# A change to a kernel

A Trainium2 kernel in raw Bass. Each change is traced through the code before it is run; then its result is given, and at the end why.

## The inputs

From the reference program:

~~~python
kernel_name = 'mk_adj_preln_d1_adj_r2_463647'
_drawn_inputs = setup_inputs
def setup_inputs(seed: int=0):
    np.random.seed(seed)
    _w = jnp.asarray
    def _rec_inputs():
        import jax
        import jax.numpy as jnp
        _gk = jax.random.key(seed)
        x = 7.22e-05 + 1 * jax.random.normal(jax.random.fold_in(_gk, 1), (64, 128, 256), jnp.float32)
        _w = (1.0 + jnp.arange(128, dtype=jnp.float32)) ** (-0.5)
        _w = _w / _w.mean()
        _pij = jnp.clip(0.03125 * _w[:, None] * _w[None, :], 0.0, 1.0)
        _a = jax.random.uniform(jax.random.fold_in(_gk, 2), (128, 128)) < _pij
        adj = _a.astype(jnp.int32)
        return (x, adj)
    x, adj = _rec_inputs()
    def _L0_gnn_setup():
        import jax, jax.numpy as jnp
        import numpy as np
        LEAKY_ALPHA = 0.01
        NEG_INF = -1000000000.0
        LN_EPS = 1e-05
        def _gat_heads(x, adj, W, a):
            O = W.shape[-1]
            Wh = jnp.einsum('bnf,hfo->bhno', x, W)
            f1 = jnp.einsum('bhno,ho->bhn', Wh, a[:, :O])
            f2 = jnp.einsum('bhno,ho->bhn', Wh, a[:, O:])
            e = f1[:, :, :, None] + f2[:, :, None, :]
            e = jnp.where(e > 0, e, LEAKY_ALPHA * e)
            e = jnp.where(adj[None, None] > 0, e, NEG_INF)
            attn = jax.nn.softmax(e, axis=-1)
            return jnp.einsum('bhnm,bhmo->bhno', attn, Wh)
        key = jax.random.key(seed)
        ks = jax.random.split(key, 10)
        B, N, F_in, F_hid, H, F_out, D_ff = (8, 1024, 256, 256, 4, 256, 256)
        s = 0.05
        return {'enc_inputs': jax.random.normal(ks[0], (B, N, F_in), jnp.float32), 'adj': jax.random.randint(ks[1], (N, N), 0, 2, jnp.int32), 'W_heads': jax.random.normal(ks[2], (H, F_in, F_hid), jnp.float32) * s, 'a_heads': jax.random.normal(ks[3], (H, 2 * F_hid), jnp.float32) * s, 'W_out': jax.random.normal(ks[4], (H * F_hid, F_out), jnp.float32) * s, 'a_out': jax.random.normal(ks[5], (2 * F_out,), jnp.float32) * s, 'w1': jax.random.normal(ks[6], (F_out, D_ff), jnp.float32) * s, 'b1': jnp.zeros((D_ff,), jnp.float32), 'w2': jax.random.normal(ks[7], (D_ff, F_out), jnp.float32) * s, 'b2': jnp.zeros((F_out,), jnp.float32), 'ln_gamma': jnp.ones((F_out,), jnp.float32), 'ln_beta': jnp.zeros((F_out,), jnp.float32)}
    _L0_gnn_all = _L0_gnn_setup()
    _L0_gnn_in = {k: v for k, v in _L0_gnn_all.items() if k in ('W_heads', 'a_heads', 'W_out', 'a_out', 'w1', 'b1', 'w2', 'b2', 'ln_gamma', 'ln_beta')}
    del _L0_gnn_all
    return {'x': x, 'adj': adj, 'L0_gnn_W_heads': _L0_gnn_in['W_heads'], 'L0_gnn_a_heads': _L0_gnn_in['a_heads'], 'L0_gnn_W_out': _L0_gnn_in['W_out'], 'L0_gnn_a_out': _L0_gnn_in['a_out'], 'L0_gnn_w1': _L0_gnn_in['w1'], 'L0_gnn_b1': _L0_gnn_in['b1'], 'L0_gnn_w2': _L0_gnn_in['w2'], 'L0_gnn_b2': _L0_gnn_in['b2'], 'L0_gnn_ln_gamma': _L0_gnn_in['ln_gamma'], 'L0_gnn_ln_beta': _L0_gnn_in['ln_beta']}
def setup_inputs(seed=0):
    import zlib
    import numpy as np
    out = dict(_drawn_inputs(seed))
    spreads = {'L0_gnn_b1': (0.0, 0.1),
     'L0_gnn_b2': (0.0, 0.1),
     'L0_gnn_ln_gamma': (1.0, 0.2),
     'L0_gnn_ln_beta': (0.0, 0.1)}
    factors = {}
    for name, (base, spread) in spreads.items():
        noise = np.random.default_rng([zlib.crc32(name.encode()), seed]).standard_normal(out[name].shape)
        drawn = base * np.exp(spread * noise) if base else spread * noise
        out[name] = jnp.asarray(drawn.astype(out[name].dtype))
    for name, factor in factors.items():
        out[name] = (out[name] * factor).astype(out[name].dtype)
    return out
~~~

## The kernel

This version passes the check below. Parts that the changes do not touch are left out, as marked.

~~~python
from contextlib import ExitStack
import concourse.bass as bass
from concourse import mybir
F32 = mybir.dt.float32
F32R = mybir.dt.float32r
I32 = mybir.dt.int32
ALU = mybir.AluOpType
ACT = mybir.ActivationFunctionType
AX_X = mybir.AxisListType.X
BIG = float(2.0 ** 100)
ALPHA = 0.01
EPS = 1e-5
def gat_block(nc, x, adj, W_heads, a_heads, W_out, a_out, w1, b1, w2, b2, gamma, beta, out):
    B, N, F = x.shape
    H, _, O = W_heads.shape
    P = 128
    assert N == P and F == O == 2 * P and H == 4
    PAIRS = B // 2
    KC = F // P
    HC = H * O // P
    WC = H * O + 2 * H
    G = 3
    GW = WC // G
    F1, F2 = H * O, H * O + H
    WO = O + 2
# ... lines 26 to 28 left out
    with ExitStack() as ctx:
        def sb(name, shape, dt=F32):
            return ctx.enter_context(nc.sbuf_tensor(name, [P] + shape, dt))
        def ps(name, banks):
            return ctx.enter_context(nc.psum_tensor(name, [P, banks, 512], F32))
        def sem(name):
            return ctx.enter_context(nc.semaphore(name))
# ... lines 36 to 52 left out
        ttr_out = sb("ttr_out", [O])
        b1_col = sb("b1_col", [KC])
        b2_b = sb("b2_b", [O])
        gamma_b = sb("gamma_b", [O])
# ... lines 57 to 102 left out
        oT_lo = sb("oT_lo", [KC, 2 * N], F32R)
        ff = sb("ff", [KC, 2 * N])
        ff_hi = sb("ff_hi", [KC, 2 * N], F32R)
        ff_lo = sb("ff_lo", [KC, 2 * N], F32R)
        y2 = sb("y2", [2, O])
        stats2 = sb("stats2", [2, 6])
# ... lines 109 to 122 left out
        ffn_ps = ps("ffn_ps", 1)
        at_v = at_ps[:, :, :].rearrange("p k c -> p (k c)")
        sc_v = sc_ps[:, :, :].rearrange("p k (h b m) -> p (k h) b m", h=2, b=2)
        sc_bank0, sc_bank1 = sc_ps[:, 0, :], sc_ps[:, 1, :]
        mix, ffn = mix_ps[:, 0, :], ffn_ps[:, 0, :]
        hT_bank = wh_ps[:, 0, :]
        def halves(bank):
            return bank.rearrange("p (a c) -> p a c", a=2)
# ... lines 131 to 149 left out
        w12_lo_set = sem("w12_lo_set")
# ... lines 151 to 207 left out
        oT_hi_set = sem("oT_hi_set")
        oT_lo_set = sem("oT_lo_set")
        ff1_done = sem("ff1_done")
        ff_set = sem("ff_set")
        ff_hi_set = sem("ff_hi_set")
        ff_lo_set = sem("ff_lo_set")
        ff2_done = sem("ff2_done")
        y2_set = sem("y2_set")
# ... lines 216 to 226 left out
        def exists(p):
            return 0 <= p < PAIRS if isinstance(p, int) else True
        def later(p, first):
            return p >= first if isinstance(p, int) else True
        def count(per_pair, p, k):
            return p * per_pair + k
        def loaded(p, par):
            return (p - par) * 8 + 16
        FIRST, LAST = 4, PAIRS - 3
        UNROLL = 2
        LOOPED = (LAST + 1 - FIRST) // UNROLL * UNROLL
        def periods(eng, period):
            for i in range(FIRST):
                period(i, i % 2)
            with eng.Fori(0, LOOPED // UNROLL) as it:
                for i in range(FIRST, FIRST + UNROLL):
                    period(it * UNROLL + i, i % 2)
            for i in range(FIRST + LOOPED, PAIRS + 3):
                period(i, i % 2)
        block = ctx.enter_context(nc.Block())
        @block.sync
        def _(sp):
# ... lines 249 to 257 left out
            sp.dma_start(w12_raw[:, 1, :, :], w2.rearrange("(c p) o -> p c o", p=P)).then_inc(w12_in, 16)
            sp.dma_start(b1_col[:, :], b1.rearrange("(c p) -> p c", p=P), allow_slow_non_contiguous=True).then_inc(rows_in, 16)
            for row, src in ((b2_b, b2), (gamma_b, gamma), (beta_b, beta)):
                sp.dma_start(row[:, :], src.rearrange("(u c) -> u c", u=1).to_broadcast([P, O])).then_inc(rows_in, 16)
            def period(i, par):
                if exists(i + 1):
                    p = i + 1
                    if later(p, 2):
                        sp.wait_ge(hn_set, count(1, p - 2, 1))
                    sp.dma_start(x_sb[:, 1 - par, :, :], x_pairs[p]).then_inc(x_in[1 - par], 16)
                if exists(i - 2):
                    p = i - 2
                    if later(p, 2):
                        sp.wait_ge(xrb_set, count(1, p - 2, 1))
                    sp.dma_start(xr[:, par, :, :], x_pairs[p]).then_inc(xr_in[par], 16)
                if exists(i - 3):
                    p = i - 3
                    sp.wait_ge(out_set, count(1, p, 1))
                    sp.dma_start(out_pairs[p], out_sb[:, :, :]).then_inc(stored, 16)
# ... lines 277 to 279 left out
        def _(pe):
            def product(dst, w_hi, w_lo, m_hi, m_lo, hi_ready=None, lo_ready=None):
                n = len(w_hi)
                for c in range(n):
                    pe.matmul(dst, w_hi[c], m_hi[c], start=(c == 0), stop=False)
                    pe.matmul(dst, w_hi[c], m_lo[c], start=False, stop=False)
                if lo_ready is not None:
                    lo_ready()
                for c in range(n):
                    last = pe.matmul(dst, w_lo[c], m_hi[c], start=False, stop=(c == n - 1))
                return last
            def transpose_h(p):
                pe.wait_ge(hn_set, count(1, p, 1))
                if later(p, 1):
                    pe.wait_ge(wh_set, count(6, p - 1, 5))
                for k in range(KC):
                    for b in range(2):
                        last = pe.transpose(hT_bank[:, (k * 2 + b) * N:(k * 2 + b + 1) * N],
                                            hn[:, b, k * P:(k + 1) * P], ident[:, :])
                last.then_inc(hT_done, 1)
# ... lines 300 to 314 left out
            def rows_of_f2(p):
                pe.wait_ge(f2_cols_set, count(1, p, 1))
                if later(p, 1):
                    pe.wait_ge(probT_set, count(2, p - 1, 1))
                for b in range(2):
                    last = pe.matmul(sc_bank0[:, b * N:(b + 1) * N], f2_cols[:, b, :], ident_r[:, :],
                                     start=True, stop=True)
                last.then_inc(f2_rows_done, 1)
            def spread_f2(p):
                pe.wait_ge(f2_rows_set, count(1, p, 1))
                if later(p, 1):
                    pe.wait_ge(probT_set, count(2, p - 1, 2))
                if isinstance(p, int) and p == 0:
                    pe.wait_ge(head_rows_set, 2)
                for h in range(H):
                    last = pe.matmul(sc_ps[:, h // 2, (h % 2) * 2 * N:(h % 2 + 1) * 2 * N], head_rows[:, h, :],
                                     f2_rows[:, :], start=True, stop=True)
                last.then_inc(f2_bcast_done, 1)
            def transpose_prob(p, b):
                pe.wait_ge(prob_set, count(2, p, b + 1))
                if b == 0 and later(p, 1):
                    pe.wait_ge(g_rows_set, count(1, p - 1, 1))
                pe.wait_ge(masked_set, count(2, p, 2))
                for h in range(H):
                    last = pe.transpose(sc_ps[:, b, h * N:(h + 1) * N], prob[:, b, h, :], ident[:, :])
                last.then_inc(probT_done, 1)
            def attend(p, b, par):
                pe.wait_ge(probT_set, count(2, p, b + 1))
                pe.wait_ge(wh_set, count(6, p, 6))
                if b == 1 or later(p, 1):
                    pe.wait_ge(y1_set, count(2, p, b))
                for c in range(HC):
                    last = pe.matmul(at_v[:, c * N:(c + 1) * N], wh[:, par, b, c * P:(c + 1) * P],
                                     probT[:, b, c // 2, :], start=True, stop=True)
                last.then_inc(at_done, 1)
            def project_out(p, b):
                pe.wait_ge(hc_hi_set, count(2, p, b + 1))
                if isinstance(p, int) and p == 0 and b == 0:
                    pe.wait_ge(wo_hi_set, 1)
                    pe.wait_ge(wo_lo_set, 1)
                if b == 0 and later(p, 1):
                    pe.wait_ge(probT2_set, count(1, p - 1, 1))
                if b == 1:
                    pe.wait_ge(wh2_set, count(2, p, 1))
                product(mix[:, 0:WO],
                        [hc_hi[:, b, c, :] for c in range(HC)], [hc_lo[:, b, c, :] for c in range(HC)],
                        [wo_hi[:, c, :] for c in range(HC)], [wo_lo[:, c, :] for c in range(HC)],
                        lo_ready=lambda: pe.wait_ge(hc_lo_set, count(2, p, b + 1))).then_inc(wo_done, 1)
            def rows_of_g(p):
                pe.wait_ge(g_cols_set, count(1, p, 1))
                if not isinstance(p, int) or p + 1 < PAIRS:
                    pe.wait_ge(masked_set, count(2, p + 1, 2))
                for b in range(2):
                    last = pe.matmul(sc_bank0[:, b * N:(b + 1) * N], g_cols[:, b, :], ident_r[:, :],
                                     start=True, stop=True)
                last.then_inc(g_rows_done, 1)
            def spread_g(p):
                pe.wait_ge(g_rows_set, count(1, p, 1))
                pe.wait_ge(wh2_set, count(2, p, 2))
                pe.matmul(mix[:, 0:2 * N], one_head_rows[:, :], g_rows[:, :],
                          start=True, stop=True).then_inc(g_bcast_done, 1)
            def transpose_prob2(p):
                pe.wait_ge(exp2_set, count(1, p, 1))
                pe.wait_ge(masked2_set, count(1, p, 1))
                for b in range(2):
                    last = pe.transpose(mix[:, b * N:(b + 1) * N], prob2[:, b, :], ident[:, :])
                last.then_inc(probT2_done, 1)
            def attend2(p):
                pe.wait_ge(probT2_set, count(1, p, 1))
                if later(p, 1):
                    pe.wait_ge(y2_set, count(1, p - 1, 1))
                for b in range(2):
                    last = pe.matmul(ffn[:, b * O:(b + 1) * O], probT2[:, b, :], wh2[:, b, 0:O],
                                     start=True, stop=True)
                last.then_inc(at2_done, 1)
            def transpose_o(p):
                pe.wait_ge(o2_set, count(1, p, 1))
                for k in range(KC):
                    for b in range(2):
                        last = pe.transpose(ffn[:, (k * 2 + b) * N:(k * 2 + b + 1) * N],
                                            o2[:, b, k * P:(k + 1) * P], ident[:, :])
                last.then_inc(oT_done, 1)
            def feed_forward1(p):
                pe.wait_ge(oT_hi_set, count(1, p, 1))
                pe.wait_ge(oT_lo_set, count(1, p, 1))
                if isinstance(p, int) and p == 0:
                    pe.wait_ge(w12_hi_set, 1)
                    pe.wait_ge(w12_lo_set, 1)
                for c in range(KC):
                    cols = slice(c * P, (c + 1) * P)
                    last = product(ffn[:, c * 2 * N:(c + 1) * 2 * N],
                                   [w12_hi[:, 0, k, cols] for k in range(KC)], [w12_lo[:, 0, k, cols] for k in range(KC)],
                                   [oT_hi[:, k, :] for k in range(KC)], [oT_lo[:, k, :] for k in range(KC)])
                last.then_inc(ff1_done, 1)
            def feed_forward2(p):
                pe.wait_ge(ff_hi_set, count(1, p, 1))
                pe.wait_ge(ff_lo_set, count(1, p, 1))
                for b in range(2):
                    t = slice(b * N, (b + 1) * N)
                    last = product(ffn[:, b * O:(b + 1) * O],
                                   [ff_hi[:, c, t] for c in range(KC)], [ff_lo[:, c, t] for c in range(KC)],
                                   [w12_hi[:, 1, c, :] for c in range(KC)], [w12_lo[:, 1, c, :] for c in range(KC)])
                last.then_inc(ff2_done, 1)
            pe.wait_ge(ident_set, 1)
            transpose_h(0)
            pe.wait_ge(ident_r_set, 1)
            def period(i, par):
                N_, A, B_, C = exists(i + 1), exists(i), exists(i - 1), exists(i - 2)
                if A:
                    project(i, 0, 0)
                if C:
                    spread_g(i - 2)
                if A:
                    project(i, 0, 1)
                if B_:
                    transpose_prob(i - 1, 0)
                if A:
                    project(i, 0, 2)
                if B_:
                    transpose_prob(i - 1, 1)
                    attend(i - 1, 0, 1 - par)
                if C:
                    transpose_prob2(i - 2)
                if A:
                    project(i, 1, 0)
                    project(i, 1, 1)
                if C:
                    attend2(i - 2)
                if A:
                    project(i, 1, 2)
                if N_:
                    transpose_h(i + 1)
                if B_:
                    attend(i - 1, 1, 1 - par)
                if A:
                    rows_of_f2(i)
                if C:
                    transpose_o(i - 2)
                if B_:
                    project_out(i - 1, 0)
                if A:
                    spread_f2(i)
                if C:
                    feed_forward1(i - 2)
                if B_:
                    project_out(i - 1, 1)
                if C:
                    feed_forward2(i - 2)
                if B_:
                    rows_of_g(i - 1)
            periods(pe, period)
        @block.scalar
        def _(act):
            def h_hi(p):
                act.wait_ge(hT_done, count(1, p, 1))
                if later(p, 1):
                    act.wait_ge(wh_done, count(6, p - 1, 6))
                act.activation(hT_hi[:, :, :].rearrange("p k t -> p (k t)"), hT_bank, ACT.Relu).then_inc(hT_hi_set, 1)
            def normalize1(p, par):
                act.wait_ge(nbias1_set, count(1, p, 1))
                if later(p, 1):
                    act.wait_ge(hT_done, count(1, p - 1, 1))
                for b in range(2):
                    last = act.activation(hn[:, b, :], x_sb[:, par, b, :], ACT.Identity,
                                          bias=nbias1[:, b:b + 1], scale=rstd1[:, b:b + 1])
                last.then_inc(hn_set, 1)
            def normalize2(p):
                act.wait_ge(nbias2_set, count(1, p, 1))
                if later(p, 1):
                    act.wait_ge(yg_set, count(1, p - 1, 1))
                for b in range(2):
                    last = act.activation(yn[:, b, :], y2[:, b, :], ACT.Identity,
                                          bias=nbias2[:, b:b + 1], scale=rstd2[:, b:b + 1])
                last.then_inc(yn_set, 1)
            normalize1(0, 0)
            act.wait_ge(wh_in, 16 * (KC + 1))
            for g in range(G):
                if g == 1:
                    h_hi(0)
                if g == G - 1:
                    act.wait_ge(wa_set, 2 * H * KC)
                c = slice(g * GW, (g + 1) * GW)
                act.copy(wh_hi[:, :, c], wh_raw[:, :, c]).then_inc(wh_hi_set, 1)
            def copy_projection(p, b, g, par):
                act.wait_ge(wh_done, count(6, p, 3 * b + g + 1))
                if later(p, 2) and b == 0 and g == 0:
                    act.wait_ge(at_done, count(2, p - 2, 2))
                act.copy(wh[:, par, b, g * GW:(g + 1) * GW], wh_ps[:, (3 * b + g) % 2, 0:GW]).then_inc(wh_set, 1)
            def softmax_exp(p, b, heads):
                if heads[0] == 0:
                    act.wait_ge(nshift_set, count(2, p, b + 1))
                    act.wait_ge(leaky_set, count(2, p, b + 1))
                    if later(p, 1):
                        act.wait_ge(probT_done, count(2, p - 1, b + 1))
                for h in heads:
                    last = act.activation(prob[:, b, h, :], masked[:, b, h, :], ACT.Exp,
                                          bias=nshift[:, b, h:h + 1], accum_out=psum_row[:, b, h:h + 1])
                if heads[-1] == H - 1:
                    last.then_inc(exp_set, 1)
            def softmax_exp2(p):
                act.wait_ge(nshift2_set, count(1, p, 1))
                act.wait_ge(leaky2_set, count(1, p, 1))
                if later(p, 1):
                    act.wait_ge(probT2_done, count(1, p - 1, 1))
                for b in range(2):
                    last = act.activation(prob2[:, b, :], masked2[:, b, :], ACT.Exp,
                                          bias=nshift2[:, b:b + 1], accum_out=psum_row2[:, b:b + 1])
                last.then_inc(exp2_set, 1)
            def copy_probT(p, b):
                act.wait_ge(probT_done, count(2, p, b + 1))
                if later(p, 1):
                    act.wait_ge(at_done, count(2, p - 1, b + 1))
                act.copy(probT[:, b, :, :].rearrange("p h m -> p (h m)"), sc_ps[:, b, :]).then_inc(probT_set, 1)
            def copy_probT2(p):
                act.wait_ge(probT2_done, count(1, p, 1))
                if later(p, 1):
                    act.wait_ge(at2_done, count(1, p - 1, 1))
                act.copy(probT2[:, :, :].rearrange("p b m -> p (b m)"), mix[:, 0:2 * N]).then_inc(probT2_set, 1)
            def elu_exp(p, b):
                act.wait_ge(at_done, count(2, p, b + 1))
                if later(p, 1):
                    act.wait_ge(y1_set, count(2, p - 1, b + 1))
                act.activation(e1[:, b, :], at_v, ACT.Exp).then_inc(e1_set, 1)
            def hc_hi_part(p, b):
                act.wait_ge(y1_set, count(2, p, b + 1))
                if later(p, 1):
                    act.wait_ge(wo_done, count(2, p - 1, b + 1))
                act.copy(hc_hi[:, b, :, :].rearrange("p c n -> p (c n)"), y1[:, b, :]).then_inc(hc_hi_set, 1)
            def elu_exp2(p):
                act.wait_ge(at2_done, count(1, p, 1))
                act.wait_ge(pinv2_set, count(1, p, 1))
                for b in range(2):
                    last = act.activation(e2[:, b, :], ffn[:, b * O:(b + 1) * O], ACT.Exp, scale=pinv2[:, b:b + 1])
                last.then_inc(e2_set, 1)
            def copy_f2_rows(p):
                act.wait_ge(f2_rows_done, count(1, p, 1))
                if later(p, 1):
                    act.wait_ge(f2_bcast_done, count(1, p - 1, 1))
                act.copy(f2_rows[:, :], sc_bank0[:, 0:2 * N]).then_inc(f2_rows_set, 1)
            def copy_g_rows(p):
                act.wait_ge(g_rows_done, count(1, p, 1))
                if later(p, 1):
                    act.wait_ge(g_bcast_done, count(1, p - 1, 1))
                act.copy(g_rows[:, :], sc_bank0[:, 0:2 * N]).then_inc(g_rows_set, 1)
            def copy_projection2(p, b):
                act.wait_ge(wo_done, count(2, p, b + 1))
                if later(p, 1):
                    act.wait_ge(at2_done, count(1, p - 1, 1))
                act.copy(wh2[:, b, :], mix[:, 0:WO]).then_inc(wh2_set, 1)
            def oT_hi_part(p):
                act.wait_ge(oT_done, count(1, p, 1))
                if later(p, 1):
                    act.wait_ge(ff1_done, count(1, p - 1, 1))
                act.copy(oT_hi[:, :, :].rearrange("p k t -> p (k t)"), ffn).then_inc(oT_hi_set, 1)
            def ff_relu(p):
                act.wait_ge(ff1_done, count(1, p, 1))
                if isinstance(p, int) and p == 0:
                    act.wait_ge(rows_in, 64)
                if later(p, 1):
                    act.wait_ge(ff_lo_set, count(1, p - 1, 1))
                for c in range(KC):
                    last = act.activation(ff[:, c, :], ffn[:, c * 2 * N:(c + 1) * 2 * N], ACT.Relu,
                                          bias=b1_col[:, c:c + 1])
                last.then_inc(ff_set, 1)
                act.wait_ge(ff_set, count(1, p, 1))
                if later(p, 1):
                    act.wait_ge(ff2_done, count(1, p - 1, 1))
                act.copy(ff_hi[:, :, :].rearrange("p c t -> p (c t)"),
                         ff[:, :, :].rearrange("p c t -> p (c t)")).then_inc(ff_hi_set, 1)
            def period(i, par):
                N_, A, B_, C, D = (exists(i + 1), exists(i), exists(i - 1), exists(i - 2), exists(i - 3))
                if A:
                    copy_projection(i, 0, 0, par)
                    copy_projection(i, 0, 1, par)
                if B_:
                    copy_probT(i - 1, 0)
                if A:
                    copy_projection(i, 0, 2, par)
                if B_:
                    copy_probT(i - 1, 1)
                if C:
                    softmax_exp2(i - 2)
                if B_:
                    elu_exp(i - 1, 0)
                if C:
                    copy_probT2(i - 2)
                if A:
                    copy_projection(i, 1, 0, par)
                if N_:
                    normalize1(i + 1, 1 - par)
                if A:
                    copy_projection(i, 1, 1, par)
                if C:
                    elu_exp2(i - 2)
                if A:
                    copy_projection(i, 1, 2, par)
                if B_:
                    hc_hi_part(i - 1, 0)
                if N_:
                    h_hi(i + 1)
                if B_:
                    elu_exp(i - 1, 1)
                if A:
                    copy_f2_rows(i)
                if C:
                    oT_hi_part(i - 2)
                if D:
                    normalize2(i - 3)
                if B_:
                    copy_projection2(i - 1, 0)
                    hc_hi_part(i - 1, 1)
                if C:
                    ff_relu(i - 2)
                if A:
                    softmax_exp(i, 0, (0, 1))
                if B_:
                    copy_projection2(i - 1, 1)
                if A:
                    softmax_exp(i, 0, (2, 3))
                if B_:
                    copy_g_rows(i - 1)
                if A:
                    softmax_exp(i, 1, (0, 1, 2, 3))
                if isinstance(i, int) and i == 0:
                    act.wait_ge(wo_in, 32)
                    act.wait_ge(woa_set, 2 * HC)
                    act.copy(wo_hi[:, :, :], wo_raw[:, :, :]).then_inc(wo_hi_set, 1)
                    act.wait_ge(w12_in, 32)
                    act.copy(w12_hi[:, :, :, :], w12_raw[:, :, :, :]).then_inc(w12_hi_set, 1)
            periods(act, period)
        @block.vector
        def _(dve):
            def statistics1(p, par):
                dve.wait_ge(x_in[par], loaded(p, par))
                for b in range(2):
                    last = dve.bn_stats(stats1[:, b, :], x_sb[:, par, b, :])
                last.then_inc(stats1_set, 1)
            def aggregate1():
                for b in range(2):
                    last = dve.bn_aggr(mv1[:, b, :], stats1[:, b, :])
                last.then_inc(mv1_set, 1)
            def h_lo(p):
                dve.wait_ge(hT_hi_set, count(1, p, 1))
                dve.scalar_tensor_tensor(hT_lo[:, :, :].rearrange("p k t -> p (k t)"), hT_bank, 0.0,
                                         hT_hi[:, :, :].rearrange("p k t -> p (k t)").bitcast(F32),
                                         ALU.max, ALU.subtract).then_inc(hT_lo_set, 1)
            def split_f2(p, par):
                dve.wait_ge(wh_set, count(6, p, 6))
                if later(p, 1):
                    dve.wait_ge(f2_rows_done, count(1, p - 1, 1))
                f2 = wh[:, par, :, F2:F2 + H]
                dve.tensor_copy(f2_cols[:, :, 0:H], f2).then_inc(f2_hi_set, 1)
                dve.wait_ge(f2_hi_set, count(1, p, 1))
                dve.tensor_tensor(f2_cols[:, :, H:2 * H], f2, f2_cols[:, :, 0:H].bitcast(F32),
                                  ALU.subtract).then_inc(f2_cols_set, 1)
            def mask_f2(p, b):
                dve.wait_ge(f2_bcast_done, count(1, p, 1))
                if later(p, 1):
                    dve.wait_ge(exp_set, count(2, p - 1, b + 1))
                dve.tensor_tensor(masked[:, b, :, :], sc_v[:, :, b, :],
                                  mask[:, :].rearrange("p (h m) -> p h m", h=1).to_broadcast([P, H, N]),
                                  ALU.add).then_inc(masked_set, 1)
            def max_f2(p, b):
                dve.wait_ge(masked_set, count(2, p, b + 1))
                dve.tensor_reduce(nmax_f2[:, b, :], masked[:, b, :, :], AX_X, ALU.max,
                                  negate=True).then_inc(nmax_f2_set, 1)
            def shift(p, b, par):
                dve.wait_ge(nmax_f2_set, count(2, p, b + 1))
                dve.tensor_tensor(nmax_s[:, b, :], nmax_f2[:, b, :], wh[:, par, b, F1:F1 + H],
                                  ALU.subtract).then_inc(nmax_s_set, 1)
                dve.wait_ge(nmax_s_set, count(2, p, b + 1))
                dve.scalar_tensor_tensor(nshift[:, b, :], nmax_s[:, b, :], ALPHA, nmax_s[:, b, :],
                                         ALU.mult, ALU.min).then_inc(nshift_set, 1)
            def leaky(p, b):
                dve.wait_ge(score_set, count(2, p, b + 1))
                s = score[:, b, :, :].rearrange("p h m -> p (h m)")
                dve.scalar_tensor_tensor(masked[:, b, :, :].rearrange("p h m -> p (h m)"), s, ALPHA, s,
                                         ALU.mult, ALU.max).then_inc(leaky_set, 1)
            def invert_sums(p, b):
                dve.wait_ge(exp_set, count(2, p, b + 1))
                dve.reciprocal(pinv[:, b, :], psum_row[:, b, :]).then_inc(pinv_set, 1)
            def clip_exp(p, b):
                dve.wait_ge(e1_set, count(2, p, b + 1))
                dve.tensor_scalar(e1[:, b, :], e1[:, b, :], 1.0, -1.0, ALU.min, ALU.add).then_inc(e1m_set, 1)
            def elu(p, b):
                dve.wait_ge(e1m_set, count(2, p, b + 1))
                dve.tensor_tensor(y1[:, b, :], at_v, e1[:, b, :], ALU.max).then_inc(y1_set, 1)
            def hc_lo_part(p, b):
                dve.wait_ge(hc_hi_set, count(2, p, b + 1))
                if later(p, 1):
                    dve.wait_ge(wo_done, count(2, p - 1, b + 1))
                dve.tensor_tensor(hc_lo[:, b, :, :].rearrange("p c n -> p (c n)"), y1[:, b, :],
                                  hc_hi[:, b, :, :].rearrange("p c n -> p (c n)").bitcast(F32),
                                  ALU.subtract).then_inc(hc_lo_set, 1)
            def split_g(p):
                dve.wait_ge(wh2_set, count(2, p, 2))
                if later(p, 1):
                    dve.wait_ge(g_rows_done, count(1, p - 1, 1))
                f2 = wh2[:, :, O + 1:O + 2]
                dve.tensor_copy(g_cols[:, :, 0:1], f2).then_inc(g_hi_set, 1)
                dve.wait_ge(g_hi_set, count(1, p, 1))
                dve.tensor_tensor(g_cols[:, :, 1:2], f2, g_cols[:, :, 0:1].bitcast(F32),
                                  ALU.subtract).then_inc(g_cols_set, 1)
            def scores2(p):
                dve.wait_ge(g_bcast_done, count(1, p, 1))
# ... lines 720 to 727 left out
                dve.tensor_tensor(nmax_s2[:, :], nmax_f22[:, :], wh2[:, :, O],
                                  ALU.subtract).then_inc(nmax_s2_set, 1)
                dve.wait_ge(nmax_s2_set, count(1, p, 1))
                dve.scalar_tensor_tensor(nshift2[:, :], nmax_s2[:, :], ALPHA, nmax_s2[:, :],
                                         ALU.mult, ALU.min).then_inc(nshift2_set, 1)
            def leaky2(p):
                dve.wait_ge(score2_set, count(1, p, 1))
                s = score2[:, :, :].rearrange("p b m -> p (b m)")
                dve.scalar_tensor_tensor(masked2[:, :, :].rearrange("p b m -> p (b m)"), s, ALPHA, s,
                                         ALU.mult, ALU.max).then_inc(leaky2_set, 1)
            def invert_sums2(p):
                dve.wait_ge(exp2_set, count(1, p, 1))
                dve.reciprocal(pinv2[:, :], psum_row2[:, :]).then_inc(pinv2_set, 1)
            def elu2(p):
                dve.wait_ge(e2_set, count(1, p, 1))
                e = e2[:, :, :].rearrange("p b o -> p (b o)")
                dve.tensor_scalar(e, e, 1.0, -1.0, ALU.min, ALU.add).then_inc(e2m_set, 1)
                dve.wait_ge(e2m_set, count(1, p, 1))
                if later(p, 1):
                    dve.wait_ge(o2b_set, count(1, p - 1, 1))
                    dve.wait_ge(oT_done, count(1, p - 1, 1))
                for b in range(2):
                    last = dve.scalar_tensor_tensor(o2[:, b, :], ffn[:, b * O:(b + 1) * O], pinv2[:, b:b + 1],
                                                    e2[:, b, :], ALU.mult, ALU.max)
                last.then_inc(o2_set, 1)
            def oT_lo_part(p):
                dve.wait_ge(oT_hi_set, count(1, p, 1))
                dve.tensor_tensor(oT_lo[:, :, :].rearrange("p k t -> p (k t)"), ffn,
                                  oT_hi[:, :, :].rearrange("p k t -> p (k t)").bitcast(F32),
                                  ALU.subtract).then_inc(oT_lo_set, 1)
            def add_residual(p):
                dve.wait_ge(ff2_done, count(1, p, 1))
                dve.wait_ge(o2b_set, count(1, p, 1))
                dve.tensor_tensor(y2[:, :, :].rearrange("p b o -> p (b o)"), ffn,
                                  o2b[:, :, :].rearrange("p b o -> p (b o)"), ALU.add).then_inc(y2_set, 1)
            def statistics2(p):
                dve.wait_ge(y2_set, count(1, p, 1))
                for b in range(2):
                    last = dve.bn_stats(stats2[:, b, :], y2[:, b, :])
                last.then_inc(stats2_set, 1)
            def aggregate2():
                for b in range(2):
                    last = dve.bn_aggr(mv2[:, b, :], stats2[:, b, :])
                last.then_inc(mv2_set, 1)
            def project_a(dst, weights, a_row):
                return dve.tensor_tensor_reduce(ttr_out[:, :], weights, a_row, 1.0, 0.0, ALU.mult, ALU.add, dst)
# ... lines 774 to 780 left out
            for k in range(KC):
                for h in range(H):
                    for half, col in ((0, F1), (1, F2)):
# ... lines 784 to 787 left out
                        n += 1
            h_lo(0)
            for g in range(G):
                c = slice(g * GW, (g + 1) * GW)
# ... lines 792 to 794 left out
                dve.tensor_tensor(wh_lo[:, :, c], wh_raw[:, :, c], wh_hi[:, :, c].bitcast(F32),
                                  ALU.subtract).then_inc(wh_lo_set, 1)
            dve.wait_ge(adj_in, 16)
            dve.tensor_scalar(mask[:, :], adj_sb[:, :], 0, -BIG, ALU.is_le, ALU.mult).then_inc(mask_set, 1)
            for h in range(H):
                last = dve.tensor_tensor(head_rows[:, h, :], ident[:, h:h + 1].to_broadcast([P, P]),
                                         ident[:, H + h:H + h + 1].to_broadcast([P, P]), ALU.add)
            last.then_inc(head_rows_set, 1)
            dve.tensor_tensor(one_head_rows[:, :], ident[:, 0:1].to_broadcast([P, P]),
                              ident[:, 1:2].to_broadcast([P, P]), ALU.add).then_inc(head_rows_set, 1)
            dve.wait_ge(mask_set, 1)
            dve.wait_ge(cols_zero, 2)
            def prepare_layer2():
                dve.wait_ge(wo_in, 32)
                n = 0
                for c in range(HC):
                    for half in range(2):
                        if n:
                            dve.wait_ge(woa_set, n)
                        project_a(wo_raw[:, c, O + half:O + half + 1], wo_raw[:, c, 0:O],
                                  a_out_b[:, half * O:(half + 1) * O]).then_inc(woa_set, 1)
                        n += 1
                dve.wait_ge(woa_set, n)
                dve.wait_ge(wo_hi_set, 1)
                dve.tensor_tensor(wo_lo[:, :, :], wo_raw[:, :, :], wo_hi[:, :, :].bitcast(F32),
                                  ALU.subtract).then_inc(wo_lo_set, 1)
                dve.wait_ge(w12_hi_set, 1)
                dve.tensor_tensor(w12_lo[:, :, :, :].rearrange("p a k o -> p (a k o)"),
                                  w12_raw[:, :, :, :].rearrange("p a k o -> p (a k o)"),
                                  w12_hi[:, :, :, :].rearrange("p a k o -> p (a k o)").bitcast(F32),
                                  ALU.subtract).then_inc(w12_lo_set, 1)
            def period(i, par):
                N_, A, B_, C, D = (exists(i + 1), exists(i), exists(i - 1), exists(i - 2), exists(i - 3))
                if B_:
                    invert_sums(i - 1, 1)
                if C:
                    scores2(i - 2)
                if D:
                    add_residual(i - 3)
                if C:
                    leaky2(i - 2)
                if D:
                    statistics2(i - 3)
                if N_:
                    statistics1(i + 1, 1 - par)
                if D:
                    dve.wait_ge(stats2_set, count(1, i - 3, 1))
                if N_:
                    dve.wait_ge(stats1_set, count(1, i + 1, 1))
                if C:
                    invert_sums2(i - 2)
                if N_:
                    aggregate1()
                if D:
                    aggregate2()
                if B_:
                    clip_exp(i - 1, 0)
                    elu(i - 1, 0)
                if C:
                    elu2(i - 2)
                if A:
                    split_f2(i, par)
                if B_:
                    hc_lo_part(i - 1, 0)
                if N_:
                    h_lo(i + 1)
                if B_:
                    clip_exp(i - 1, 1)
                    elu(i - 1, 1)
                if C:
                    oT_lo_part(i - 2)
                if A:
                    mask_f2(i, 0)
                    mask_f2(i, 1)
                if B_:
                    hc_lo_part(i - 1, 1)
                if A:
                    max_f2(i, 0)
                    shift(i, 0, par)
                    leaky(i, 0)
                    max_f2(i, 1)
                    shift(i, 1, par)
                if B_:
                    split_g(i - 1)
                if A:
                    leaky(i, 1)
                    invert_sums(i, 0)
                if isinstance(i, int) and i == 0:
                    prepare_layer2()
            periods(dve, period)
        @block.gpsimd
        def _(pool):
            def scale_and_bias(mv, veps, nmean, r, nbias, mv_set, veps_set, rstd_set, nbias_set, p):
                pool.wait_ge(mv_set, count(1, p, 1))
                pool.tensor_tensor(nmean[:, :], mv[:, :, 0], neg_one[:, :], ALU.mult)
                pool.tensor_tensor(veps[:, :], mv[:, :, 1], eps_row[:, :], ALU.add).then_inc(veps_set, 1)
                pool.wait_ge(veps_set, count(1, p, 1))
                pool.tensor_tensor(r[:, :], veps[:, :], neg_half[:, :], ALU.pow).then_inc(rstd_set, 1)
                pool.wait_ge(rstd_set, count(1, p, 1))
                pool.tensor_tensor(nbias[:, :], nmean[:, :], r[:, :], ALU.mult).then_inc(nbias_set, 1)
            def ff_lo_part(p):
                pool.wait_ge(ff_hi_set, count(1, p, 1))
                if later(p, 1):
                    pool.wait_ge(ff2_done, count(1, p - 1, 1))
                pool.tensor_tensor(ff_lo[:, :, :].rearrange("p c t -> p (c t)"),
                                   ff[:, :, :].rearrange("p c t -> p (c t)"),
                                   ff_hi[:, :, :].rearrange("p c t -> p (c t)").bitcast(F32),
                                   ALU.subtract).then_inc(ff_lo_set, 1)
            def normalize_prob(p, b):
                pool.wait_ge(pinv_set, count(2, p, b + 1))
                pool.tensor_tensor(prob[:, b, :, :], prob[:, b, :, :],
                                   pinv[:, b, :].rearrange("p (h m) -> p h m", m=1).to_broadcast([P, H, N]),
                                   ALU.mult).then_inc(prob_set, 1)
            def add_f1(p, b, par):
                pool.wait_ge(masked_set, count(2, p, b + 1))
                pool.tensor_tensor(score[:, b, :, :], masked[:, b, :, :],
                                   wh[:, par, b, F1:F1 + H].rearrange("p (h m) -> p h m", m=1).to_broadcast([P, H, N]),
                                   ALU.add).then_inc(score_set, 1)
            def add_f1_layer2(p):
                pool.wait_ge(masked2_set, count(1, p, 1))
                pool.tensor_tensor(score2[:, :, :], masked2[:, :, :], wh2[:, :, O:O + 1].to_broadcast([P, 2, N]),
                                   ALU.add).then_inc(score2_set, 1)
            def add_b2(p):
                pool.wait_ge(o2_set, count(1, p, 1))
                if later(p, 1):
                    pool.wait_ge(y2_set, count(1, p - 1, 1))
                pool.tensor_tensor(o2b[:, :, :], o2[:, :, :],
                                   b2_b[:, :].rearrange("p (b o) -> p b o", b=1).to_broadcast([P, 2, O]),
                                   ALU.add).then_inc(o2b_set, 1)
            def add_beta(p, par):
                pool.wait_ge(xr_in[par], loaded(p, par))
                pool.tensor_tensor(xrb[:, :, :], xr[:, par, :, :],
                                   beta_b[:, :].rearrange("p (b o) -> p b o", b=1).to_broadcast([P, 2, O]),
                                   ALU.add).then_inc(xrb_set, 1)
            def finish(p):
                pool.wait_ge(yn_set, count(1, p, 1))
                pool.tensor_tensor(yg[:, :, :], yn[:, :, :],
                                   gamma_b[:, :].rearrange("p (b o) -> p b o", b=1).to_broadcast([P, 2, O]),
                                   ALU.mult).then_inc(yg_set, 1)
                pool.wait_ge(yg_set, count(1, p, 1))
                pool.wait_ge(xrb_set, count(1, p, 1))
                if later(p, 1):
                    pool.wait_ge(stored, count(16, p - 1, 16))
                pool.tensor_tensor(out_sb[:, :, :], yg[:, :, :], xrb[:, :, :], ALU.add).then_inc(out_set, 1)
            pool.memset(neg_half[:, :], -0.5).then_inc(neg_set, 1)
            pool.memset(eps_row[:, :], EPS).then_inc(neg_set, 1)
            pool.memset(neg_one[:, :], -1.0).then_inc(neg_set, 1)
            pool.memset(ident[:, :], 0.0).then_inc(ident_zero, 1)
            pool.wait_ge(ident_zero, 1)
            pool.affine_select(out=ident[:, :], in_=ident[:, :], compare_op=ALU.not_equal, fill=1.0, base=0,
                               pattern=[[-1, P]], channel_multiplier=1).then_inc(ident_set, 1)
            pool.wait_ge(neg_set, 3)
            scale_and_bias(mv1, veps1, nmean1, rstd1, nbias1, mv1_set, veps1_set, rstd1_set, nbias1_set, 0)
            pool.memset(f2_cols[:, :, :].bitcast(F32), 0.0).then_inc(cols_zero, 1)
            pool.memset(g_cols[:, :, :].bitcast(F32), 0.0).then_inc(cols_zero, 1)
            pool.wait_ge(rows_in, 64)
            def period(i, par):
                N_, A, B_, C, D = (exists(i + 1), exists(i), exists(i - 1), exists(i - 2), exists(i - 3))
                if B_:
                    normalize_prob(i - 1, 1)
                if C:
                    add_f1_layer2(i - 2)
                if N_:
                    scale_and_bias(mv1, veps1, nmean1, rstd1, nbias1, mv1_set, veps1_set, rstd1_set, nbias1_set, i + 1)
                if D:
                    scale_and_bias(mv2, veps2, nmean2, rstd2, nbias2, mv2_set, veps2_set, rstd2_set, nbias2_set, i - 3)
                    add_beta(i - 3, 1 - par)
                if C:
                    add_b2(i - 2)
                if D:
                    finish(i - 3)
                if A:
                    add_f1(i, 0, par)
                if C:
                    ff_lo_part(i - 2)
                if A:
                    add_f1(i, 1, par)
                    normalize_prob(i, 0)
            periods(pool, period)
_INS = ['x', 'adj', 'L0_gnn_W_heads', 'L0_gnn_a_heads', 'L0_gnn_W_out', 'L0_gnn_a_out', 'L0_gnn_w1', 'L0_gnn_b1',
        'L0_gnn_w2', 'L0_gnn_b2', 'L0_gnn_ln_gamma', 'L0_gnn_ln_beta']
def kernel(**inputs):
# ... lines 977 to 981 left out
    for name in _INS:
        a = np.ascontiguousarray(inputs[name])
        arrays[f"in_{name}"] = a
        args.append(nc.dram_tensor(f"in_{name}", a.shape, mybir.dt.from_np(a.dtype), kind="ExternalInput").ap())
    out = nc.dram_tensor("out_0", inputs['x'].shape, F32, kind="ExternalOutput").ap()
# ... lines 987 to 990 left out
~~~

## The check

Each version is built for the chip and then run in the instruction-level simulator with its race detector on. The run must end, and the outputs must be finite and agree with the reference within bounds. A version can fail by a data race, a semaphore race, a deadlock, NaN or inf, wrong values, a read of memory that it has not written, or a refusal by the build. The simulator fills memory that was never written with NaN and refuses most reads of bytes that still belong to an earlier tile.

## Change 1, to the kernel above

~~~diff
--- before.py
+++ after.py
@@ -405,10 +405,10 @@
                     last = product(ffn[:, c * 2 * N:(c + 1) * 2 * N],
                                    [w12_hi[:, 0, k, cols] for k in range(KC)], [w12_lo[:, 0, k, cols] for k in range(KC)],
                                    [oT_hi[:, k, :] for k in range(KC)], [oT_lo[:, k, :] for k in range(KC)])
-                last.then_inc(ff1_done, 1)
+                    last.then_inc(ff1_done, 1)
             def feed_forward2(p):
-                pe.wait_ge(ff_hi_set, count(1, p, 1))
-                pe.wait_ge(ff_lo_set, count(1, p, 1))
+                pe.wait_ge(ff_hi_set, count(KC, p, KC))
+                pe.wait_ge(ff_lo_set, count(KC, p, KC))
                 for b in range(2):
                     t = slice(b * N, (b + 1) * N)
                     last = product(ffn[:, b * O:(b + 1) * O],
@@ -564,23 +564,22 @@
             def oT_hi_part(p):
                 act.wait_ge(oT_done, count(1, p, 1))
                 if later(p, 1):
-                    act.wait_ge(ff1_done, count(1, p - 1, 1))
+                    act.wait_ge(ff1_done, count(KC, p - 1, KC))
                 act.copy(oT_hi[:, :, :].rearrange("p k t -> p (k t)"), ffn).then_inc(oT_hi_set, 1)
             def ff_relu(p):
-                act.wait_ge(ff1_done, count(1, p, 1))
                 if isinstance(p, int) and p == 0:
                     act.wait_ge(rows_in, 64)
                 if later(p, 1):
-                    act.wait_ge(ff_lo_set, count(1, p - 1, 1))
+                    act.wait_ge(ff_lo_set, count(KC, p - 1, KC))
                 for c in range(KC):
-                    last = act.activation(ff[:, c, :], ffn[:, c * 2 * N:(c + 1) * 2 * N], ACT.Relu,
-                                          bias=b1_col[:, c:c + 1])
-                last.then_inc(ff_set, 1)
-                act.wait_ge(ff_set, count(1, p, 1))
+                    act.wait_ge(ff1_done, count(KC, p, c + 1))
+                    act.activation(ff[:, c, :], ffn[:, c * 2 * N:(c + 1) * 2 * N], ACT.Relu,
+                                   bias=b1_col[:, c:c + 1]).then_inc(ff_set, 1)
                 if later(p, 1):
                     act.wait_ge(ff2_done, count(1, p - 1, 1))
-                act.copy(ff_hi[:, :, :].rearrange("p c t -> p (c t)"),
-                         ff[:, :, :].rearrange("p c t -> p (c t)")).then_inc(ff_hi_set, 1)
+                for c in range(KC):
+                    act.wait_ge(ff_set, count(KC, p, c + 1))
+                    act.copy(ff_hi[:, c, :], ff[:, c, :]).then_inc(ff_hi_set, 1)
             def period(i, par):
                 N_, A, B_, C, D = (exists(i + 1), exists(i), exists(i - 1), exists(i - 2), exists(i - 3))
                 if A:
@@ -856,13 +855,12 @@
                     split_f2(i, par)
                 if B_:
                     hc_lo_part(i - 1, 0)
-                if N_:
-                    h_lo(i + 1)
                 if B_:
                     clip_exp(i - 1, 1)
+                if C:
+                    oT_lo_part(i - 2)
+                if B_:
                     elu(i - 1, 1)
-                if C:
-                    oT_lo_part(i - 2)
                 if A:
                     mask_f2(i, 0)
                     mask_f2(i, 1)
@@ -872,6 +870,9 @@
                     max_f2(i, 0)
                     shift(i, 0, par)
                     leaky(i, 0)
+                if N_:
+                    h_lo(i + 1)
+                if A:
                     max_f2(i, 1)
                     shift(i, 1, par)
                 if B_:
@@ -893,13 +894,12 @@
                 pool.wait_ge(rstd_set, count(1, p, 1))
                 pool.tensor_tensor(nbias[:, :], nmean[:, :], r[:, :], ALU.mult).then_inc(nbias_set, 1)
             def ff_lo_part(p):
-                pool.wait_ge(ff_hi_set, count(1, p, 1))
                 if later(p, 1):
                     pool.wait_ge(ff2_done, count(1, p - 1, 1))
-                pool.tensor_tensor(ff_lo[:, :, :].rearrange("p c t -> p (c t)"),
-                                   ff[:, :, :].rearrange("p c t -> p (c t)"),
-                                   ff_hi[:, :, :].rearrange("p c t -> p (c t)").bitcast(F32),
-                                   ALU.subtract).then_inc(ff_lo_set, 1)
+                for c in range(KC):
+                    pool.wait_ge(ff_hi_set, count(KC, p, c + 1))
+                    pool.tensor_tensor(ff_lo[:, c, :], ff[:, c, :], ff_hi[:, c, :].bitcast(F32),
+                                       ALU.subtract).then_inc(ff_lo_set, 1)
             def normalize_prob(p, b):
                 pool.wait_ge(pinv_set, count(2, p, b + 1))
                 pool.tensor_tensor(prob[:, b, :, :], prob[:, b, :, :],
~~~

### Trace

1. The hunks, in order.
- `feed_forward1`: `then_inc(ff1_done, 1)` moves into the `c` loop, two increments per pair. `ffn` is `ffn_ps[:, 0, :]`, one bank of 512 fp32.
- `feed_forward2`: waits on `ff_hi_set` and `ff_lo_set` become `count(KC, p, KC)`.
- `oT_hi_part`: its `ff1_done` wait is rescaled.
- `ff_relu`: the single wait is split per half `c`. Relu and the `ff_hi` copy each run and increment per half.
- Vector `period`: `h_lo(i + 1)` moves after `leaky(i, 0)`, and `oT_lo_part(i - 2)` moves before `elu(i - 1, 1)`.
- `ff_lo_part`: split per half, with `ff_hi_set` waits per half.

2. Counts. KC = 256/128 = 2. `ff1_done` gains 2 per pair: 2 after pair 0, 4 after pair 1, and 64 after pair 31 (PAIRS = 32). `ff_relu(0)` waits for 1 then 2, and `ff_relu(5)` for 11 then 12. The only other printed reader is `oT_hi_part(p)`, which waits for 2(p-1)+2 = 2p, the total before pair p. `ff_set`, `ff_hi_set` and `ff_lo_set` also gain 2 per pair, and their waits use `count(KC, ...)`. For p = 31, `feed_forward2` waits for 64 on both. Each semaphore has one incrementing engine, so the counts agree.

3. Reuse of `ff`, `ff_hi` and `ff_lo`. Does Relu of pair p overwrite `ff` while GpSimd still reads pair p-1? `act.wait_ge(ff_lo_set, count(KC, p - 1, KC))` requires both GpSimd halves of p-1 to be complete. `ff_hi` is rewritten after `ff2_done` of p-1, and so is `ff_lo`. The copy of half c waits for `ff_set` to reach 2p+c+1, so its same-engine read follows completion of the write. GpSimd reads half c after `ff_hi_set` reaches 2p+c+1, and by then the Relu of that half is complete too. `pool` operands are SBUF only, the shapes are [128, 256], and the dtypes are as before. Nothing is left open on these three buffers.

4. The vector order for `oT_lo_part(i - 2)`. Could it close a cycle ahead of `elu(i - 1, 1)`? It waits for `oT_hi_set`, and scalar reaches that after `elu_exp(i - 1, 1)` and `copy_f2_rows(i)`. The former needs `attend(i - 1, 1)`, whose wait is `y1_set` at 2(i-1)+1, met by the earlier `elu(i - 1, 0)`. `copy_f2_rows(i)` needs `rows_of_f2(i)`, which needs `f2_cols_set` from the earlier `split_f2(i)`. `transpose_o(i - 2)` needs `o2_set` from the earlier `elu2`. On the tensor queue none of the entries up to `transpose_o` needs `y1_set` of (i-1, 1). No cycle appears. `elu(i - 1, 1)` reads `at_v` later, and the next `attend(i, 0)` waits for `y1_set` at 2i, so the longer-held banks stay protected.

5. The vector order for `h_lo(i + 1)`. It now follows `leaky(i, 0)`, which needs `score_set` from `add_f1(i, 0)`. GpSimd reaches that after `finish(i - 3)`, which needs `yn_set` from `normalize2(i - 3)`, and after `add_b2(i - 2)`. `normalize2` needs `nbias2_set`, fed by the earlier `aggregate2`. None of these needs `hT_lo_set` of i+1. `mask_f2(i, ...)` needs `spread_f2(i)`, which follows `project_out(i - 1, 0)`; that needs `hc_lo_set` of (i-1, 0), issued earlier on vector. At i = 0 the chain is shorter, since B_, C and D are absent. From i = 4 on the full chain applies and still has no back edge in the printed lines.

6. Does `h_lo(i + 1)` still read an intact `hT_bank`, which is bank 0 of `wh_ps`? The next writer of that bank is `project(i + 1, 0, 0)`, and the body of `project` is left out, so its wait is not visible. The last earlier user of bank 0 is piece 4, and `transpose_h` waits for `wh_set` at 6(p-1)+5, which fits. The verdict is not rested on this hidden wait.

7. The split of `ff1_done` and the bank. The tensor engine issues `product` for c = 0 into `ffn[:, 0:256]`, six matmuls, and the last carries the first increment. It then issues the six matmuls for c = 1 into `ffn[:, 256:512]`, with no wait between the two products: the calls pass no `lo_ready`, and the loop holds no `pe.wait_ge`. Scalar, with p = 0, passes `act.wait_ge(ff1_done, 1)` and runs `act.activation(ff[:, 0, :], ffn[:, 0:256], ACT.Relu, ...)`.

8. What orders that activation against the c = 1 matmuls? Candidates are `ff_lo_set` of p-1, `rows_in`, and `ff1_done` at 2p+2. The first two concern other work. The third is waited for only before the c = 1 activation, after the c = 0 activation has been issued. In the other direction, the tensor engine does not wait for `ff_set`; its next wait is in `project_out(i - 1, 1)`, after both products. So the scalar read and the second product's writes are unordered in both directions.

9. Are disjoint columns enough? `ps("ffn_ps", 1)` gives [128, 1, 512] fp32, 2 KiB per partition, so bytes 0..1023 and 1024..2047 sit in one bank and both accesses cover all four quadrants. The Trainium skill's PSUM page states that a TensorE write and a ScalarE access to one bank and quadrant at once collide, even at disjoint columns, and asks for guards by bank rather than by address. The six matmuls of c = 1 follow back to back, so the overlap window is real whenever scalar is already at the wait. Scalar may arrive late because of `hc_hi_part(i - 1, 1)`, but no semaphore makes it late.

10. Do the printed lines respect banks elsewhere? `project_out` with b = 1 waits for `wh2_set` before writing `mix`, and `spread_f2` signals only after filling both score banks. `feed_forward1` formerly signalled after both halves too. In the tail, pair 31 in period 33 has the same exposure. The c = 1 `start=True` clears written-bits over the bank, but the c = 0 sums are complete and the bits do not alter data, so the values would survive apart from the collision.

11. Weighing. Counts, buffer reuse and vector order close on the printed waits. The one fault is the scalar read of `ffn[:, 0:256]` against matmul writes to `ffn[:, 256:512]`, unordered from pair 0 on. The race detector is expected to report this PSUM bank conflict first. Neither a hang nor wrong values from another cause is supported by any step.

Verdict before the run: it fails with a data race (chance of passing: 5 in 100).

### Result

The version failed with a data race.

~~~text
PsumBankConflict: PSUM bank conflict (core 0): Activation READ(ffn_ps) and the earlier PE WRITE(ffn_ps) both use PSUM bank 7, partitions 0-31, and nothing orders them: the earlier instruction is PE instruction #285 and engine Activation is only synchronized with PE instructions through #279.
Prior Instruction I-526 :  PE Matmult out=[dt.float32@ffn_ps_set+256:[[512, 128], [1, 256]]] in=[dt.float32r@oT_hi_set+256:[[512, 128], [1, 256]], dt.float32r@w12_lo_set+384:[[1024, 128], [1, 128]]] start_tensor_calc=False stop_tensor_calc=True tile_size=(128, 128) tile_position=(0, 0)  update:S[ff1_done]++1
Current Instruction I-1968 : ACT Activation wait:S[ff1_done]>=1 out=[dt.float32@ff_set:[[512, 128], [1, 256]]] in=[dt.float32@ffn_ps_set:[[512, 128], [1, 256]], dt.float32@b1_col_set:[[2, 128], [1, 1]], 1, 0] func=ActivationFunctionType.Relu  update:S[ff_set]++1
~~~

## Trying a fix

Steps 7 to 9 found this fault. The message's PE instruction #285, I-526, is the second half's final matmul and itself increments `ff1_done`; Activation I-1968 waits only for `ff1_done` >= 1 and reads bank 7 while synchronized with PE through #279. The Relu needs both halves' increments.

~~~diff
--- before.py
+++ after.py
@@ -572,6 +572,6 @@
                 if later(p, 1):
                     act.wait_ge(ff_lo_set, count(KC, p - 1, KC))
+                act.wait_ge(ff1_done, count(KC, p, KC))
                 for c in range(KC):
-                    act.wait_ge(ff1_done, count(KC, p, c + 1))
                     act.activation(ff[:, c, :], ffn[:, c * 2 * N:(c + 1) * 2 * N], ACT.Relu,
                                    bias=b1_col[:, c:c + 1]).then_inc(ff_set, 1)
~~~

Both Relu reads now follow the last matmul of `feed_forward1`, and `feed_forward2` rewrites bank 7 only after both `ff_hi_set` increments, hence after both Relus. The count reaches 2p + 2 without needing anything from the Relu, so no cycle is added. The per-half Relu, copy and GpSimd subtraction stay. The remaining risk is the moved `h_lo(i + 1)`, whose consumer `project` is left out; its printed dependencies close, so passing is likely. Chance of passing: 90 in 100.

The patched version passed the check.

The run confirms that the bank conflict is gone, and the check found no second fault behind it; the patched version was not run on a chip. The patch cures the fault. It gives up the overlap of the first Relu with the second product: the odd counts of `ff1_done` remain, but no printed wait uses them. The per-half Relu, copy and subtraction stay. No hunk was run alone.

## Why change 1 failed

The deciding rule is to guard PSUM by bank and quadrant, not by address. It comes from the Trainium skill's PSUM page. Before the change, the single increment after the `c` loop and the one wait ahead of both Relus gave that guard.

A chip would be exposed too: that page reports error status 1004 and mostly wrong data for colliding readers when the accesses overlap. Whether they overlap in this kernel was not run.

The trace in hindsight. Steps 7 to 9 decided it. Step 8 names `project_out(i - 1, 1)` as the place of the tensor engine's next wait; in period 33 B_ is absent, and the next wait is in `feed_forward2`, also after both products.

Step 6 met the left-out `project` and rested no verdict on it. Step 4's statement about the tensor queue also takes in the calls of `project`, whose waits are not printed, and does not say so. The patched version keeps the vector order of steps 4 and 5, the moved `h_lo(i + 1)` of step 6, and the per-half counts and buffer reuse of steps 2 and 3. It passed, so none of these failed in the simulator.

To carry over. When a completion signal for a PSUM tile is split per column half, check whether both halves share a bank and quadrant. If they do, every access by another engine to that bank and quadrant must be ordered against every write there: either it waits for the write to complete, or the write waits for it.
